# A change to a kernel

A Trainium2 kernel in Tile for eight cores. Each change is traced through the code before it is run; then its result is given, and at the end why.

## The inputs

From the reference program:

~~~python
kernel_name = 'mk_prb_d2_jaxref_r8_20e143'
~~~

The reference program's inputs, by name, type and shape, before any split over the cores:

~~~text
L0_attn_x: bfloat16 [16, 512, 128]
L0_attn_W_kv_down: bfloat16 [128, 128]
L0_attn_W_k_up: bfloat16 [128, 128]
L0_attn_W_v_up: bfloat16 [128, 128]
L0_attn_W_q: bfloat16 [128, 128]
L0_attn_W_q_rope: bfloat16 [128, 32]
L0_attn_W_k_rope: bfloat16 [128, 32]
L0_attn_W_o: bfloat16 [128, 128]
L0_ffn_norm_gamma: bfloat16 [128]
L0_ffn_slot_norm_gamma: bfloat16 [128]
L0_ffn_slot_embeds: bfloat16 [8, 64, 128]
L0_ffn_w1: bfloat16 [8, 128, 512]
L0_ffn_b1: bfloat16 [8, 512]
L0_ffn_w2: bfloat16 [8, 512, 128]
L0_ffn_b2: bfloat16 [8, 128]
L1_attn_w_kv_down: bfloat16 [128, 128]
L1_attn_w_kv_up: bfloat16 [128, 2048]
L1_attn_w_q: bfloat16 [128, 1024]
L1_attn_w_out: bfloat16 [1024, 128]
L1_ffn_gate_w: bfloat16 [16, 128]
L1_ffn_expert_bias: bfloat16 [16]
L1_ffn_w_gate: bfloat16 [16, 128, 128]
L1_ffn_w_up: bfloat16 [16, 128, 128]
L1_ffn_w_down: bfloat16 [16, 128, 128]
L1_ffn_shared_gate_w: bfloat16 [128, 128]
L1_ffn_shared_up_w: bfloat16 [128, 128]
L1_ffn_shared_down_w: bfloat16 [128, 128]
~~~

## The kernel

This version passes the check below.

~~~python
import numpy as np
import concourse.bass as bass
import concourse.tile as tile
from concourse import mybir
F32 = mybir.dt.float32
F16 = mybir.dt.float16
BF16 = mybir.dt.bfloat16
ALU = mybir.AluOpType
ACT = mybir.ActivationFunctionType
AX = mybir.AxisListType
def input_shard_spec():
    return {"L0_attn_x": (("core_a", "core_b", "hbm"), None, None)}
def _consts():
    import ml_dtypes
    p = np.arange(128)
    c = {}
    c["ident"] = np.eye(128)
    elo = np.zeros((128, 128)); ehi = np.zeros((128, 128))
    elo[p, p % 64] = 1; ehi[p, 64 + p % 64] = 1
    c["elo"] = elo; c["ehi"] = ehi
    r = (p % 64)[:, None]
    col = np.arange(64)[None, :]
    ehi[p % 64 == 63, 0:64] = 1; ehi[p % 64 == 63, 127] = 0
    c["mt"] = np.where((col > r) | (r == 63), -1e30, 0.0)
    slo = np.zeros((128, 128)); shi = np.zeros((128, 128))
    slo[p, p % 64] = 1; slo[p % 64 == 0, 64:] = 1; slo[p % 64 == 0, 0] = 0
    shi[p, 64 + p % 64] = 1
    c["slo"] = slo; c["shi"] = shi
    c["tt"] = np.where((r > col), -1e30, 0.0)
    c["tt0"] = np.where((r > col) | (r == 0), -1e30, 0.0)
    c["m0"] = np.where(col > r, -1e30, 0.0)
    sel = np.zeros((128, 4, 128))
    for i in range(4):
        sel[2 * i, i] = 1; sel[8 + 2 * i, i] = 1
        sel[64 + 2 * i + 1, i] = 1; sel[72 + 2 * i + 1, i] = 1
    c["sel"] = sel.reshape(128, 512)
    place = np.zeros((128, 4, 128))
    for s in range(4):
        for i in range(32):
            place[32 * s + i, s, i] = 1
    c["place"] = place.reshape(128, 512)
    esel = np.zeros((128, 512))
    for e in range(8):
        esel[e, 64 * e:64 * e + 64] = 1
    c["esel"] = esel
    offs, arrs, o = {}, [], 0
    for k, v in c.items():
        offs[k] = (o, v.shape[1]); arrs.append(v); o += v.shape[1]
    bf = np.concatenate(arrs, 1).astype(ml_dtypes.bfloat16)
    km = np.zeros((128, 12), np.float32)
    km[0:32] = 1
    for i in range(12):
        km[32 + 8 * i:40 + 8 * i, i] = 1
    inv = 1.0 / 10000.0 ** (np.arange(0, 32, 2, dtype=np.float32) / 32)
    fr = np.outer(np.arange(512, dtype=np.float32), inv).astype(np.float32)
    cs = np.cos(fr).T.astype(np.float32)
    sn = np.sin(fr).T.astype(np.float32)
    cos32 = np.concatenate([cs, cs], 0); sin32 = np.concatenate([-sn, sn], 0)
    cs16 = np.concatenate([np.tile(cos32, (4, 1)), np.tile(sin32, (4, 1))], 1).astype(np.float16)
    return bf, offs, cs16, km
def kernel(tc, ins, outs):
    from contextlib import ExitStack
    nc = tc.nc
    with ExitStack() as es:
        es.enter_context(nc.allow_low_precision(reason="fp16 intermediates"))
        k = Kernel()
        k.nc, k.tc = nc, tc
        k.I = {n: v[:] for n, v in ins.items()}
        k.out = outs[0][:]
        k.wp = es.enter_context(tc.sbuf_pool(name="w", bufs=1))
        k.sp = es.enter_context(tc.sbuf_pool(name="s", bufs=2))
        k.pp = es.enter_context(tc.sbuf_pool(name="pt", bufs=3))
        k.st_pool = es.enter_context(tc.psum_pool(name="st", bufs=2))
        k.g_pool = es.enter_context(tc.psum_pool(name="g", bufs=1))
        k.run()
SHARED = {"q10": "eet0", "q11": "eet1", "k10": "ee0", "k11": "ee1", "v10": "rawgu", "y10": "hT", "de": "hT", "vy11": "w12",
          "x1": "wkvu", "ln20xl": "ln10xl", "ln21xl": "ln10xr", "rawd": "yT1", "mine": "zz0", "every0": "eet0", "every1": "eet1", "wTd": "zz1"}
class Kernel:
    def W(self, shape, dt, name):
        return self.wp.tile(shape, dt, name=name, tag=SHARED.get(name, name))
    def G(self, shape=None, dt=F32, name=None):
        return self.g_pool.tile(shape or [128, 512], dt, name=name or "g", tag="s", bufs=4)
    def heat(self, tile, n, start=False):
        for _ in range(n):
            self.mm(tile[:, 288:512], self.ones16[:], self.hot[:], start, False)
    def S(self, shape, dt, name, bufs=None):
        return self.sp.tile(shape, dt, name=name, tag=name, bufs=bufs)
    def mm(self, o, l, r, start=True, stop=True):
        return self.nc.tensor.matmul(o, lhsT=l, rhs=r, start=start, stop=stop, skip_group_check=True)
    def copy(self, eng, o, i, mul=None):
        nc = self.nc
        if eng is nc.scalar:
            nc.scalar.copy(o, i) if mul is None else nc.scalar.mul(o, i, mul)
        else:
            eng.tensor_copy(o, i) if mul is None else eng.tensor_scalar(o, i, mul, None, ALU.mult)
    def C(self, k):
        o, n = self.offs[k]
        return self.cb[:, o:o + n]
    def pow_(self, o, i, n, half):
        self.last_pow = self.nc.gpsimd.tensor_tensor(o, i, self.powc[:, 8:8 + n] if half else self.powc[:, 0:n], ALU.pow)
    def transposes(self, srcs, o_psum, dt):
        for j, s in enumerate(srcs):
            self.nc.tensor.transpose(o_psum[:, j, :], s, self.id16[:] if dt == F16 else self.C("ident"))
    def load(self, name, shape, src, eng=None, dt=BF16):
        t = self.W(shape, dt, name)
        (eng or self.nc.sync).dma_start(out=t[:], in_=src)
        return t
    def const_loads(self):
        nc, W = self.nc, self.W
        bfc, self.offs, cs16, km = _consts()
        self.bf_d = nc.inline_tensor(bfc, name="cbf")
        self.cs_d = nc.inline_tensor(cs16, name="ccs")
        self.km_d = nc.inline_tensor(km, name="ckm")
        self.id16 = W([128, 128], F16, "id16")
        self.ones16 = W([128, 128], F16, "ones16")
        self.powc = W([128, 16], F32, "powc")
        nc.vector.memset(self.powc[:, 0:8], -0.5)
        nc.vector.memset(self.powc[:, 8:16], 0.5)
        nc.vector.memset(self.ones16[:], 1.0)
        self.hot = W([128, 224], F16, "hot")
        nc.gpsimd.memset(self.hot[:], 0.5)
        self.heat(self.G(name="heat"), 60, True)
        self.hls = [W([128, 4, 128], BF16, f"hl{j}") for j in range(2)]
        for h in self.hls:
            nc.gpsimd.memset(h[:], 0.0)
    def loads(self):
        nc, I, W, load = self.nc, self.I, self.W, self.load
        P = nc.gpsimd
        self.xt = load("xt", [128, 2, 4, 128], I["L0_attn_x"].rearrange("b (p t) d -> p b t d", t=4))
        self.cb = W([128, self.bf_d.shape[1]], BF16, "cb")
        nc.scalar.dma_start(out=self.cb[:], in_=self.bf_d[:])
        self.wkd = load("wkd", [128, 128], I["L0_attn_W_kv_down"])
        self.wku = load("wku", [128, 128], I["L0_attn_W_k_up"], nc.scalar)
        self.wkr = load("wkr", [128, 32], I["L0_attn_W_k_rope"])
        self.wqr = load("wqr", [128, 32], I["L0_attn_W_q_rope"])
        self.wq0 = load("wq0", [128, 128], I["L0_attn_W_q"])
        self.wvu = load("wvu", [128, 128], I["L0_attn_W_v_up"])
        self.cs = load("cs", [128, 1024], self.cs_d[:], None, F16)
        self.kmc = load("kmc", [128, 12], self.km_d[:], None, F32)
        self.slot = load("slot", [128, 4, 128], I["L0_ffn_slot_embeds"].rearrange("e s d -> (e s) d").rearrange("(t p) d -> p t d", p=128))
        self.gam = W([128, 2], BF16, "gam")
        nc.sync.dma_start(out=self.gam[:, 0:1], in_=I["L0_ffn_norm_gamma"].unsqueeze(1))
        nc.sync.dma_start(out=self.gam[:, 1:2], in_=I["L0_ffn_slot_norm_gamma"].unsqueeze(1))
        self.b1p = W([128, 512], BF16, "b1p")
        P.memset(self.b1p[:], 0.0)
        self.gwr = W([128, 128], BF16, "gwr")
        P.memset(self.gwr[:], 0.0)
        nc.sync.dma_start(out=self.b1p[0:8, :], in_=I["L0_ffn_b1"])
        self.w12 = W([128, 8192], BF16, "w12")
        self.w1 = self.w12[:, 0:4096].rearrange("p (e h) -> p e h", e=8)
        self.w2 = self.w12[:, 4096:8192].rearrange("p (e d) -> p e d", d=128)
        nc.sync.dma_start(out=self.w1, in_=I["L0_ffn_w1"].rearrange("e d h -> d e h"))
        nc.sync.dma_start(out=self.w2, in_=I["L0_ffn_w2"].rearrange("e (c p) d -> p (e c) d", p=128))
        self.b2bc = W([128, 4, 128], BF16, "b2bc")
        b2v = I["L0_ffn_b2"].rearrange("(j a) d -> a j d", a=2)
        for a in range(2):
            nc.sync.dma_start(out=self.b2bc[64 * a:64 * a + 64], in_=b2v[a].partition_broadcast(64))
        self.wo0 = load("wo0", [128, 128], I["L0_attn_W_o"])
        self.wkd1 = load("wkd1", [128, 128], I["L1_attn_w_kv_down"])
        self.wkvu = load("wkvu", [128, 2048], I["L1_attn_w_kv_up"])
        self.wq1 = load("wq1", [128, 1024], I["L1_attn_w_q"])
        nc.sync.dma_start(out=self.gwr[0:16, :], in_=I["L1_ffn_gate_w"])
        self.ebias = W([128, 16], BF16, "ebias")
        nc.sync.dma_start(out=self.ebias[:], in_=I["L1_ffn_expert_bias"].partition_broadcast(128))
        self.raw = {}
        for nm, k, sk in (("g", "w_gate", "shared_gate_w"), ("u", "w_up", "shared_up_w"), ("d", "w_down", "shared_down_w")):
            if nm == "g":
                rawgu = W([128, 2, 17, 128], BF16, "rawgu")
            t = W([128, 17, 128], BF16, "rawd") if nm == "d" else rawgu[:, "gu".index(nm)]
            nc.sync.dma_start(out=t[:, 0:16, :], in_=I["L1_ffn_" + k].rearrange("e i d -> i e d"))
            nc.sync.dma_start(out=t[:, 16, :], in_=I["L1_ffn_" + sk])
            self.raw[nm] = t
        self.wo1 = load("wo1", [128, 8, 128], I["L1_attn_w_out"].rearrange("(c p) d -> p c d", p=128))
    def prep_l0(self):
        nc, W, G, mm = self.nc, self.W, self.G, self.mm
        V, P = nc.vector, nc.gpsimd
        V.tensor_copy(self.id16[:], self.C("ident"))
        gp = G([128, 1, 128], BF16)
        self.transposes([self.wkd[:]], gp, BF16)
        wkT = W([128, 128], BF16, "wkT")
        V.tensor_copy(wkT[:], gp[:, 0, :])
        rsw = W([128, 4, 32], BF16, "rsw")
        for src, o in ((self.wqr, 0), (self.wkr, 2)):
            P.tensor_copy(rsw[:, o, :], src[:])
            P.tensor_copy(rsw[:, o + 1, 0:16], src[:, 16:32])
            P.tensor_copy(rsw[:, o + 1, 16:32], src[:, 0:16])
        g0 = G()
        mm(g0[:, 0:128], wkT[:], self.wku[:])
        mm(g0[:, 256:320], wkT[:], rsw[:, 2:4, :].rearrange("p a b -> p (a b)"))
        mm(g0[:, 128:256], wkT[:], self.wvu[:])
        self.wzq = W([128, 2, 128], F16, "wzq")
        self.wzk = W([128, 2, 128], F16, "wzk")
        V.memset(self.wzq[:], 0.0)
        V.memset(self.wzk[:], 0.0)
        wr = self.wr = W([128, 2, 2, 32], F16, "wr")
        for ab in range(2):
            P.tensor_copy(wr[:, ab, 0, :], rsw[:, ab, :])
        V.tensor_copy(wr[:, :, 1, :], g0[:, 256:320].rearrange("p (a r) -> p a r", a=2))
        P.tensor_copy(self.wzq[:, 0, 32:128], self.wq0[:, 0:96])
        P.tensor_copy(self.wzq[:, 1, 32:64], self.wq0[:, 96:128])
        V.tensor_copy(self.wzk[:, 0, 32:128], g0[:, 0:96])
        V.tensor_copy(self.wzk[:, 1, 32:64], g0[:, 96:128])
        self.wv0 = W([128, 128], F16, "wv0")
        V.tensor_copy(self.wv0[:], g0[:, 128:256])
    def prep_l1(self):
        nc, W, G, mm = self.nc, self.W, self.G, self.mm
        gp = G([128, 2, 128], BF16)
        self.transposes([self.wkd1[:], self.gwr[:]], gp, BF16)
        wkT1 = W([128, 2, 128], BF16, "wkT1")
        nc.vector.tensor_copy(wkT1[:], gp[:])
        self.gwT = wkT1[:, 1, 0:16]
        self.wkv = W([128, 2048], F16, "wkv")
        for j in range(4):
            yield
            g = G()
            mm(g[:], wkT1[:, 0, :], self.wkvu[:, 512 * j:512 * j + 512])
            nc.vector.tensor_copy(self.wkv[:, 512 * j:512 * j + 512], g[:])
    def prep_ffn(self, nm):
        G = self.G
        t = self.W([128, 17, 128], BF16, "wT" + nm)
        for c0 in range(0, 17, 8):
            n = min(8, 17 - c0)
            g = G([128, 8, 128], BF16)
            self.transposes([self.raw[nm][:, c0 + j, :] for j in range(n)], g, BF16)
            self.nc.vector.tensor_copy(t[:, c0:c0 + n, :], g[:, 0:n, :])
            self.wT[nm] = t
            yield
    def stats(self, mv, srcs):
        V = self.nc.vector
        for t, src in enumerate(srcs):
            stt = self.S([128, 6], F32, "bst", 4)
            V.bn_stats(stt[:], src)
            V.bn_aggr(mv[:, t, :], stt[:])
    def norm_in(self):
        nc, W = self.nc, self.W
        V, P, A = nc.vector, nc.gpsimd, nc.scalar
        mv = W([128, 8, 2], F32, "lmv")
        sq = W([128, 16], F32, "lsq")
        rstd = W([128, 8], F32, "lrstd")
        xl = W([128, 2, 4, 128], F16, "ln10xl")
        for b in range(2):
            bs = slice(4 * b, 4 * b + 4)
            self.stats(mv[:, bs], [self.xt[:, b, t, :] for t in range(4)])
            V.tensor_scalar(sq[:, bs], mv[:, bs, 1], 1e-5, None, ALU.add)
            A.activation(sq[:, bs], sq[:, bs], ACT.Sqrt)
            V.reciprocal(rstd[:, bs], sq[:, bs])
            for t in range(4):
                V.tensor_scalar(xl[:, b, t, :], self.xt[:, b, t, :], mv[:, 4 * b + t, 0:1], rstd[:, 4 * b + t:4 * b + t + 1], ALU.subtract, ALU.mult)
            self.xlT.append(self.transposed(xl[:, b], f"xlT{b}", A, True))
        A.activation(sq[:, 8:16], mv[:, :, 1], ACT.Sqrt, scale=128.0)
        n1 = W([128, 8], F32, "ln1")
        P.tensor_tensor(n1[:], sq[:, 8:16], rstd[:], ALU.mult)
        sc = W([128, 8], F32, "lsc")
        V.tensor_scalar(sc[:], n1[:], 1e-12, None, ALU.max)
        V.reciprocal(sc[:], sc[:])
        xr = W([128, 2, 4, 128], F16, "ln10xr")
        for b in range(2):
            for t in range(4):
                P.tensor_scalar(xr[:, b, t, :], xl[:, b, t, :], sc[:, 4 * b + t:4 * b + t + 1], float(128 ** 0.5), ALU.mult, ALU.mult)
        self.xr = [xr[:, b] for b in range(2)]
    def layernorm(self, src, pfx):
        nc, W = self.nc, self.W
        V = nc.vector
        mv = W([128, 4, 2], F32, pfx + "mv")
        self.stats(mv, [src[:, t, :] for t in range(4)])
        ve = W([128, 4], F32, pfx + "ve")
        V.tensor_scalar(ve[:], mv[:, :, 1], 1e-5, None, ALU.add)
        rstd = W([128, 4], F32, pfx + "rstd")
        self.pow_(rstd[:], ve[:], 4, False)
        xl = W([128, 4, 128], F16, pfx + "xl")
        for t in range(4):
            V.tensor_scalar(xl[:, t, :], src[:, t, :], mv[:, t, 0:1], rstd[:, t:t + 1], ALU.subtract, ALU.mult)
        return xl
    def transposed(self, src, name, eng, natural):
        g = self.G([128, 4, 128], F16)
        self.transposes([src[:, t, :] for t in range(4)], g, F16)
        o = self.W([128, 512], F16, name)
        if natural:
            self.copy(eng, o.rearrange("d (p t) -> d t p", t=4), g[:])
        else:
            self.copy(eng, o[:], g.rearrange("d t p -> d (t p)"))
        return o
    def slots_stats(self):
        nc, W = self.nc, self.W
        P, A = nc.gpsimd, nc.scalar
        smv = W([128, 4, 2], F32, "smv")
        self.stats(smv, [self.slot[:, t, :] for t in range(4)])
        sn2 = W([128, 4], F32, "sn2")
        P.tensor_tensor(sn2[:], smv[:, :, 0], smv[:, :, 0], ALU.mult)
        P.tensor_tensor(sn2[:], sn2[:], smv[:, :, 1], ALU.add)
        self.sni = W([128, 4], F32, "sni")
        last = A.activation(self.sni[:], sn2[:], ACT.Sqrt, scale=128.0)
        warm = W([128, 1], F32, "warm")
        self.after(A.activation(warm[:], self.powc[:, 0:1], ACT.Exp), last)
    def slots_norm(self):
        nc, W = self.nc, self.W
        V, P = nc.vector, nc.gpsimd
        sni = self.sni
        V.tensor_scalar(sni[:], sni[:], 1e-12, None, ALU.max)
        V.reciprocal(sni[:], sni[:])
        snh = W([128, 4, 128], F16, "snh")
        for t in range(4):
            V.tensor_scalar(snh[:, t, :], self.slot[:, t, :], sni[:, t:t + 1], None, ALU.mult)
        gamf = self.gamf = W([128, 2], F32, "gamf")
        V.tensor_copy(gamf[:], self.gam[:])
        gg = W([128, 1], F32, "gg")
        V.scalar_tensor_tensor(gg[:], gamf[:, 0:1], float(128 ** 0.5), gamf[:, 1:2], ALU.mult, ALU.mult)
        gsn = self.G([128, 4, 128], F16)
        self.transposes([snh[:, t, :] for t in range(4)], gsn, F16)
        self.snT = W([128, 512], F16, "snT")
        V.tensor_scalar(self.snT[:], gsn.rearrange("p t q -> p (t q)"), gg[:], None, ALU.mult)
    def rope(self):
        W, V = self.W, self.nc.vector
        gA, gB = self.G(), self.G()
        for b in range(2):
            for ab, g in ((0, gA), (1, gB)):
                self.mm(g[64 * b:64 * b + 64, :], self.wr[:, ab].rearrange("p a r -> p (a r)"), self.xlT[b][:])
        ra = W([128, 512], F16, "ra")
        rb = W([128, 512], F16, "rb")
        self.rp = W([128, 512], F16, "rope")
        V.tensor_tensor(ra[:], gA[:], self.cs[:, 0:512], ALU.mult)
        V.tensor_tensor(rb[:], gB[:], self.cs[:, 512:1024], ALU.mult)
        V.tensor_tensor(self.rp[:], ra[:], rb[:], ALU.add)
    def l0_proj(self, b):
        W, V, A, P, mm = self.W, self.nc.vector, self.nc.scalar, self.nc.gpsimd, self.mm
        zz = W([128, 2, 2, 512], F16, f"zz{b}")
        kms = []
        v = W([128, 4, 16, 9], F16, f"v0{b}")
        P.memset(v[:, :, :, 8:9], 1.0)
        self.pr[b] = (zz, kms, v)
        for z in range(2):
            for s, w in ((1, self.wzk), (0, self.wzq)):
                g = self.G()
                mm(g[:], w[:, z, :], self.xlT[b][:], True, False)
                mm(g[:], self.C("place")[:, 128 * (2 * b + s):128 * (2 * b + s) + 128], self.rp[:], False, True)
                self.copy(V if s or b else A, zz[:, z, s, :], g[:])
                yield
            for h in range(12 * z, 16 if z else 12):
                if h % 8 == 0:
                    kms.append(self.pp.tile([128, 8, 512], F16, name="km", tag="cbc", bufs=4))
                o, m = kms[h // 8][:, h % 8, :], self.kmc[:, h % 12:h % 12 + 1]
                if b and h % 2:
                    P.tensor_scalar(o, zz[:, z, 1, :], m, 0.0, ALU.mult, ALU.add)
                else:
                    V.tensor_scalar(o, zz[:, z, 1, :], m, None, ALU.mult)
                if h % 4 == 3:
                    yield
            if z == 0:
                g = self.G()
                for t in range(4):
                    mm(g[:, 128 * t:128 * t + 128], self.xlT[b][:, 128 * t:128 * t + 128], self.wv0[:])
                V.tensor_copy(v[:, :, :, 0:8], g.rearrange("p (t h d) -> p t h d", t=4, h=16))
                yield
    def att_max(self, M, q, k, i, half=True):
        mm, V, C = self.mm, self.nc.vector, self.C
        rows = [slice(0, 64), slice(64, 128)]
        for parts in (((3, 0),), ((2, 0),), ((1, 0), (0, 256))):
            gs = [self.G(name="S") for _ in rows]
            for qb, o in parts:
                n = 128 * (qb + 1)
                for a, g in enumerate(gs):
                    r = rows[a] if half else slice(0, 128)
                    mm(g[:, o:o + n], q[a][r, 128 * qb:128 * qb + 128], k[a][r, 0:n], o == 0, False)
            for sel, m, d in (("elo", "m0", 128), ("ehi", "mt", 64)):
                for g, r in zip(gs, rows):
                    for qb, o in parts:
                        e = o + 128 * (qb + 1) - d
                        mm(g[:, e:e + 64], C(sel)[r, :], C(m)[r, :], False, d == 64)
            for a, g in enumerate(gs):
                for qb, o in parts:
                    V.tensor_reduce(M[:, qb, 2 * i + a:2 * i + a + 1], g[:, o:o + 128 * (qb + 1)], AX.X, ALU.max, negate=True)
            yield
    def att_mT(self, M):
        P = self.nc.gpsimd
        self.hi = getattr(self, "hi", 0) + 1
        hl = self.hls[self.hi % 2]
        V = self.nc.vector
        V.tensor_copy(hl[:, :, 0:8], M[:])
        V.tensor_tensor(hl[:, :, 8:16], M[:], hl[:, :, 0:8], ALU.subtract)
        V.tensor_copy(hl[:, :, 64:80], hl[:, :, 0:16])
        g = self.G([128, 4, 128], BF16, name="gmT")
        self.transposes([hl[:, t, :] for t in range(4)], g, BF16)
        mT = self.S([128, 512], BF16, "mT")
        V.tensor_copy(mT[:], g.rearrange("p t q -> p (t q)"))
        return mT
    def att_exp(self, q, k, i, mT, scale, half=True):
        mm, C = self.mm, self.C
        dt = F16 if mT is not None else BF16
        pt = self.pp.tile([128, 2, 10, 128], dt, name="pt", tag="pt")
        rows = [slice(0, 64), slice(64, 128)]
        for base, parts in ((0, ((0, 0),)), (4, ((1, 0), (3, 384))), (8, ((2, 0),))):
            stp = self.st_pool.tile([128, 2, 512], F32, name="st", tag="st")
            sts = [stp[:, a, :] for a in range(2)]
            w = sum(512 - 128 * kb for kb, _ in parts)
            for kb, o in parts:
                n = 512 - 128 * kb
                for a, st in enumerate(sts):
                    r = rows[a] if half else slice(0, 128)
                    mm(st[:, o:o + n], k[a][r, 128 * kb:128 * kb + 128], q[a][r, 128 * kb:512], o == 0, mT is None)
            if mT is not None:
                for kb, o in parts:
                    n = 512 - 128 * kb
                    for st, r in zip(sts, rows):
                        mm(st[:, o:o + n], C("sel")[r, 128 * i:128 * i + 128], mT[r, 128 * kb:512], False, False)
                for sel, m, d in (("slo", "tt0", 0), ("shi", "tt", 64)):
                    for st, r in zip(sts, rows):
                        for kb, o in parts:
                            mm(st[:, o + d:o + d + 64], C(sel)[r, :], C(m)[r, :], False, d == 64)
            nb = w // 128
            ex = self.nc.scalar.activation(pt[:, :, base:base + nb, :], stp[:, :, 0:w].rearrange("p a (j q) -> p a j q", q=128), ACT.Exp, scale=scale)
            self.after(ex, *self.gelus)
            self.exps.append(ex)
            if mT is None:
                d = pt[:, :, base:base + nb:3, :] if nb == 4 and base else pt[:, :, base:base + 1, :]
                self.nc.gpsimd.affine_select(out=d, in_=d, pattern=[[0, 2], [0, d.shape[2]], [1, 128]],
                                             compare_op=ALU.is_ge, fill=0.0, base=0, channel_multiplier=-1)
            yield pt
    PB = (0, 4, 8, 7)
    def pv(self, o, pt, a, vt, h, first):
        for qb in range(4):
            for kb in range(qb + 1):
                self.mm(o[:, qb, :], pt[:, a, self.PB[kb] + qb - kb, :], vt[:, kb, h, :], first, qb == 3 and kb == 3)
                first = False
    def l0_attn(self, b, zz, kms, v, safe, z):
        if z == 0:
            self.ys[b] = self.W([128, 4, 16, 8], F16, f"y0{b}")
        y = self.ys[b]
        prev = None
        mT = None
        q = lambda i: [zz[:, (8 * z + 2 * i + a) // 12, 0, :] for a in range(2)]
        k = lambda i: [kms[z][:, 2 * i + a, :] for a in range(2)]
        if safe:
            M = self.S([128, 4, 8], F32, "M")
            for i in range(4):
                yield from self.att_max(M, q(i), k(i), i, False)
            mT = self.att_mT(M)
        for i in range(4):
            for c, pt in enumerate(self.att_exp(q(i), k(i), i, mT, float(40 ** -0.5), False)):
                if prev and c < 2:
                    self.l0_pv(b, y, v, prev, c)
                yield
            prev = (pt, z, i)
        for a in range(2):
            self.l0_pv(b, y, v, prev, a)
            yield
    def l0_pv(self, b, y, v, prev, a):
        V = self.nc.vector
        pt, z, i = prev
        if i == 0 and a == 0:
            self.acc0 = self.G(name="acc0")
        acc = self.acc0[:, 0:288].rearrange("p (t h d) -> p t h d", t=4, h=8)
        self.pv(acc[:, :, 2 * i + a, :], pt, a, v, 8 * z + 2 * i + a, i == 0 and a == 0)
        if i == 3 and a == 1:
            rc = self.RC[:, 2 * b + z]
            V.reciprocal(rc, acc[:, :, :, 8:9])
            V.tensor_tensor(y[:, :, 8 * z:8 * z + 8, :], acc[:, :, :, 0:8], rc.to_broadcast([128, 4, 8, 8]), ALU.mult)
    def moe_side(self, b, side):
        mm, V, A = self.mm, self.nc.vector, self.nc.scalar
        l, r = (self.snT, self.xrT[b]) if side == 0 else (self.xrT[b], self.snT)
        if side == 0 and b == 0:
            self.de = self.W([128, 2, 4, 512], F16, "de")
        if side == 0:
            self.ee[b] = self.W([128, 2, 4, 512], F16, f"ee{b}")
        e = self.de[:, b] if side == 0 else self.W([128, 4, 512], F16, f"eet{b}")
        st = self.S([128, 4, 2], F32, "mst", 4)
        dg = self.S([128, 4, 128], F16, "mdg", 2)
        for k in range(4):
            g = self.G()
            mm(g[:], l[:, 128 * k:128 * k + 128], r[:])
            V.tensor_reduce(st[:, k, 0:1], g[:], AX.X, ALU.max, negate=True)
            self.exps.append(A.activation(e[:, k, :], g[:], ACT.Exp, bias=st[:, k, 0:1], accum_out=st[:, k, 1:2]))
            yield
        yield "half"
        V.reciprocal(st[:, :, 1], st[:, :, 1])
        for k in range(4):
            V.tensor_scalar(dg[:, k, :], self.id16[:], st[:, k, 1:2], None, ALU.mult)
        yield
        for t in range(4):
            g = self.G()
            for k in range(4):
                mm(g[:, 128 * k:128 * k + 128], e[:, k, 128 * t:128 * t + 128], dg[:, k, :], k == 0, k == 3)
            self.copy(A if t % 2 and side == 0 else V, self.ee[b][:, side, t, :], g[:])
            yield
        if side == 0:
            gs = self.G()
            for t in range(4):
                mm(gs[:], self.xr[b][:, t, :], self.ee[b][:, 0, t, :], t == 0, t == 3)
            V.tensor_scalar(self.slT[:, b, :], gs[:], self.gamf[:, 0:1], None, ALU.mult)
            yield
    def moe_h(self, b):
        for c in range(4):
            g = self.G()
            self.mm(g[:], self.b1p[:, 128 * c:128 * c + 128], self.C("esel"), True, False)
            for e in range(8):
                self.mm(g[:, 64 * e:64 * e + 64], self.w1[:, e, 128 * c:128 * c + 128], self.slT[:, b, 64 * e:64 * e + 64], False, e == 7)
            ge = self.nc.scalar.activation(self.hT[:, c, b, :], g[:], ACT.Gelu)
            if not self.gelus:
                self.pre = list(self.exps)
            self.after(ge, *self.pre)
            self.gelus.append(ge)
            yield
    def moe_eo(self, b):
        g = self.G([128, 4, 128])
        for a in range(2):
            for j in range(4):
                e = 2 * j + a
                yield
                for c in range(4):
                    self.mm(g[64 * a:64 * a + 64, j, :], self.hT[:, c, b, 64 * e:64 * e + 64], self.w2[:, 4 * e + c, :], c == 0, c == 3)
        self.nc.vector.tensor_tensor(self.eo[:, b], g[:], self.b2bc[:], ALU.add)
    def l0_out(self, b):
        V, mm = self.nc.vector, self.mm
        y, e2, x1 = self.ys[b], self.ee[b][:, 1], self.x1
        g = self.G([128, 4, 128], F16)
        self.transposes([y[:, t].rearrange("p h d -> p (h d)") for t in range(4)], g, F16)
        yT = self.W([128, 512], F16, f"yT0{b}")
        V.tensor_copy(yT[:], g.rearrange("d t p -> d (t p)"))
        yTs = yT.rearrange("d (p t) -> d t p", t=4)
        yield
        g = self.G([128, 4, 128])
        for t in range(4):
            for j in range(4):
                mm(g[:, t, :], e2[:, j, 128 * t:128 * t + 128], self.eo[:, b, j, :], t == 0 and j == 0, False)
            mm(g[:, t, :], yTs[:, t, :], self.wo0[:], False, t == 3)
        V.tensor_tensor(x1[:, b], self.xt[:, b], g[:], ALU.add)
        yield
    def ln2(self, b):
        l = self.layernorm(self.x1[:, b], f"ln2{b}")
        yield
        g = self.G([128, 4, 128], F16)
        self.transposes([l[:, t, :] for t in range(4)], g, F16)
        self.nc.vector.tensor_copy(self.xn1T[:, b].rearrange("d (p t) -> d t p", t=4), g[:])
        yield
    def routing(self, b):
        nc, S = self.nc, self.S
        V, A, P = nc.vector, nc.scalar, nc.gpsimd
        xs = self.xn1T[:, b].rearrange("d (p t) -> d t p", t=4)
        g = self.G([128, 4, 16])
        for t in range(4):
            self.mm(g[:, t, :], xs[:, t, :], self.gwT)
        s = S([128, 4, 16], F32, "rs")
        self.after(A.activation(s[:], g[:], ACT.Exp, scale=-1.0), *self.gelus[-1:])
        yield
        V.tensor_scalar(s[:], s[:], 1.0, None, ALU.add)
        V.reciprocal(s[:], s[:])
        se = S([128, 4, 16], F32, "rse")
        V.tensor_tensor(se[:], s[:], self.ebias[:].unsqueeze(1).to_broadcast([128, 4, 16]), ALU.add)
        mr = S([128, 4, 16], F32, "rmr")
        for t in range(4):
            m8 = S([128, 8], F32, "m8")
            V.max(m8[:], se[:, t, :])
            V.match_replace(mr[:, t, :], m8[:], se[:, t, :], -1e30)
            if t % 2:
                yield
        V.tensor_tensor(mr[:], mr[:], se[:], ALU.not_equal)
        V.tensor_tensor(s[:], s[:], mr[:], ALU.mult)
        sm = S([128, 4], F32, "rsm")
        V.tensor_reduce(sm[:], s[:], AX.X, ALU.add)
        V.reciprocal(sm[:], sm[:])
        cw = S([128, 4, 16], F16, "rcw")
        V.scalar_tensor_tensor(cw[:], s[:], 2.826, sm[:].unsqueeze(2).to_broadcast([128, 4, 16]), ALU.mult, ALU.mult)
        yield
        gt = self.G([128, 4, 128], F16)
        for t in range(4):
            nc.tensor.transpose(gt[0:16, t, :], cw[:, t, :], self.id16[:])
        cT = S([16, 512], F16, "rcT")
        V.tensor_copy(cT.rearrange("e (p t) -> e t p", t=4), gt[0:16])
        nc.sync.dma_start(out=self.cd[b], in_=cT[:])
    def scale_inputs(self, b, hh):
        nc = self.nc
        t = self.xc[b][hh] = self.pp.tile([128, 8, 512], F16, name="cbc", tag="cbc", bufs=4)
        nc.sync.dma_start(out=t[:], in_=self.cd[b][8 * hh:8 * hh + 8, :].partition_broadcast(128))
        for e in range(8):
            self.after(nc.gpsimd.tensor_tensor(t[:, e, :], t[:, e, :], self.xn1T[:, b], ALU.mult), self.last_pow)
            yield
    def l1_proj(self, b):
        W, mm, A = self.W, self.mm, self.nc.scalar
        x = self.xn1T[:, b]
        q = W([128, 8, 512], F16, f"q1{b}")
        k = W([128, 8, 512], F16, f"k1{b}")
        if b == 0:
            v = W([128, 4, 16, 65], F16, "v10")
            y = W([128, 4, 16, 64], F16, "y10")
        else:
            vy = W([128, 8256], F16, "vy11")
            v = vy[:, 0:4160].rearrange("p (t h d) -> p t h d", t=4, h=16)
            y = vy[:, 4160:8256].rearrange("p (t h d) -> p t h d", t=4, h=16)
        self.nc.gpsimd.memset(v[:, :, :, 64:65], 1.0)
        V = self.nc.vector
        self.qkvy[b] = (q, k, v, y)
        for p in range(8):
            g = self.G()
            mm(g[:], self.wq1[:, 128 * p:128 * p + 128], x)
            self.copy(A, q[:, p, :], g[:], 0.125)
            g = self.G()
            mm(g[:], self.wkv[:, 128 * p:128 * p + 128], x)
            self.copy(V if p % 2 or b == 0 else A, k[:, p, :], g[:])
            yield
        for t in range(4):
            for hh in range(2):
                g = self.G()
                mm(g[:], x[:, 128 * t:128 * t + 128], self.wkv[:, 1024 + 512 * hh:1536 + 512 * hh])
                self.copy(V if hh or (t % 2 and b == 0) else A, v[:, t, 8 * hh:8 * hh + 8, 0:64], g.rearrange("p (h d) -> p h d", d=64))
            yield
    def l1_max(self, b, p0, p1):
        q, k, v, y = self.qkvy[b]
        M = self.S([128, 4, 8], F32, "M")
        if p1 - p0 < 4:
            self.nc.gpsimd.memset(M[:], 0.0)
        for p in range(p0, p1):
            yield from self.att_max(M, [q[:, p, :]] * 2, [k[:, p, :]] * 2, p - p0)
        mT = self.att_mT(M)
        for p in range(p0, p1):
            self.mTs[b, p] = (mT, p - p0)
        yield
    def l1_exp(self, b):
        for p in range(8):
            while (b, p) not in self.mTs:
                yield
            q, k, v, y = self.qkvy[b]
            mT, i = self.mTs[b, p]
            for c, pt in enumerate(self.att_exp([q[:, p, :]] * 2, [k[:, p, :]] * 2, i, mT, 1.0)):
                if self.prev and c < 2:
                    self.l1_pv(c)
                yield
            self.prev = (pt, b, p)
    def l1_pv(self, a):
        V, A = self.nc.vector, self.nc.scalar
        pt, b, p = self.prev
        q, k, v, y = self.qkvy[b]
        h = 2 * p + a
        acc = self.G([128, 4, 65], name="acc")
        self.pv(acc, pt, a, v, h, True)
        rc = self.S([128, 4, 1], F32, "rc1", 4)
        V.reciprocal(rc[:], acc[:, :, 64:65])
        if (b == 0 or p < 3) and (a or p % 2):
            for t in range(4):
                A.activation(y[:, t, h, :], acc[:, t, 0:64], ACT.Copy, scale=rc[:, t, :])
        else:
            V.tensor_tensor(y[:, :, h, :], acc[:, :, 0:64], rc[:].to_broadcast([128, 4, 64]), ALU.mult)
    def l1_out(self, b):
        nc, mm = self.nc, self.mm
        y = self.qkvy[b][3].rearrange("p t h d -> p t (h d)")
        yT = self.W([128, 8, 512], F16, "yT1")
        for t in range(4):
            g = self.G([128, 8, 128], F16)
            self.transposes([y[:, t, 128 * c:128 * c + 128] for c in range(8)], g, F16)
            self.copy(nc.scalar if t % 2 else nc.vector, yT[:, :, 128 * t:128 * t + 128], g[:])
            yield
        go = self.G([128, 4, 128])
        yield
        yTs = yT.rearrange("d c (p t) -> d c t p", t=4)
        for t in range(4):
            for c in range(8):
                mm(go[:, t, :], yTs[:, c, t, :], self.wo1[:, c, :], c == 0, c == 7)
            yield
        nc.vector.tensor_tensor(self.x1[:, b], self.x1[:, b], go[:], ALU.add)
    def ffn(self, b):
        mm, V, A = self.mm, self.nc.vector, self.nc.scalar
        x = self.xn1T[:, b]
        acc = self.G([128, 4, 128], name="accf")
        def down(e, h):
            hs = h.rearrange("i (p t) -> i t p", t=4)
            for t in range(4):
                mm(acc[:, t, :], hs[:, t, :], self.wT["d"][:, e, :], e == 0 and t == 0, e == 16)
        pend = []
        for e in range(17):
            if e % 3 < 2:
                st = self.st_pool.tile([128, 2, 512], F32, name="stf", tag="st")
                gt, ut = st[:, 0, :], st[:, 1, :]
            else:
                gt, ut = self.G(name="fg")[:], self.G(name="fu")[:]
            mm(gt, self.wT["g"][:, e, :], x)
            mm(ut, self.wT["u"][:, e, :], self.xc[b][e // 8][:, e % 8, :] if e < 16 else x)
            sg = self.S([128, 512], F16, "sg", 2)
            si = A.activation(sg[:], gt, ACT.Silu)
            self.after(si, *self.exps[-8:])
            h = self.S([128, 512], F16, "hf", 3)
            V.tensor_tensor(h[:], sg[:], ut, ALU.mult)
            pend.append((e, h))
            if len(pend) > 2:
                down(*pend.pop(0))
            yield
        for a in pend:
            down(*a)
        V.tensor_tensor(self.mine[:, b], acc[:], self.x1[:, b], ALU.add)
        yield
    def stage_a(self, safe):
        nc, W = self.nc, self.W
        self.loads()
        self.xl, self.xr, self.xlT, self.xrT = [], [], [], []
        self.exps, self.gelus = [], []
        self.ys, self.ee, self.qkvy, self.mTs = {}, {}, {}, {}
        self.pr, self.mx = {}, {}
        self.prep_l0()
        self.norm_in()
        self.slots_stats()
        self.rope()
        weave, seq = self.weave, self.seq
        weave((self.l0_proj(0), 1))
        self.slots_norm()
        for b in range(2):
            self.xrT.append(self.transposed(self.xr[b], f"xrT{b}", nc.vector, False))
        self.slT = W([128, 2, 512], F16, "slT")
        self.eo = W([128, 2, 4, 128], F16, "eo")
        def l0_both(b):
            for z in range(2):
                yield from self.l0_attn(b, *self.pr[b], safe, z)
        D0, D1, E0, E1 = [self.moe_side(b, s) for s in range(2) for b in range(2)]
        def half(g):
            for x in g:
                if x == "half":
                    return
                yield
        weave((seq(half(D0), half(D1), D0, half(E0), D1, half(E1)), 2, 200), (l0_both(0), 3), (seq(self.prep_l1(), self.prep_ffn("g"), self.prep_ffn("u")), 1))
        weave((self.l0_proj(1), 1))
        self.hT = W([128, 4, 2, 512], F16, "hT")
        with self.prio(300):
            weave((self.moe_h(0), 1))
        with self.prio(600):
            weave((self.moe_h(1), 1))
            weave((seq(self.moe_eo(0), self.moe_eo(1)), 3), (seq(E0, E1), 1))
        self.x1 = W([128, 2, 4, 128], F32, "x1")
        weave((l0_both(1), 2), (seq(self.l0_out(0), self.ln2(0), self.l1_proj(0)), 2, 400))
        weave((self.l1_max(0, 0, 2), 1))
        weave((seq(self.l0_out(1), self.ln2(1)), 1, 2000))
        self.prev = None
        def scaled(b):
            self.xc[b] = []
            for hh in range(2):
                self.xc[b].append(None)
                yield from self.scale_inputs(b, hh)
        weave((self.l1_exp(0), 1),
              (seq(self.l1_max(0, 2, 4), self.l1_max(0, 4, 6), self.l1_proj(1), self.l1_max(0, 6, 8), self.l1_max(1, 0, 4), self.l1_max(1, 4, 8)), 1),
              (seq(self.routing(0), self.prep_ffn("d"), self.routing(1)), -6))
        weave((self.l1_exp(1), 1), (scaled(0), 1), (self.l1_out(0), -4), (scaled(1), -12))
        for a in range(2):
            self.l1_pv(a)
    def weave(self, *specs):
        live = [[sp[0], sp[1], sp[2] if len(sp) > 2 else 0] for sp in specs]
        while live:
            for e in list(live):
                if e[1] < 0:
                    e[1] = e[1] + 1 or 1
                    continue
                for _ in range(e[1]):
                    with self.prio(e[2]):
                        done = next(e[0], "end") == "end"
                    if done:
                        live.remove(e)
                        break
    def prio(self, n):
        from contextlib import nullcontext
        return self.tc.high_priority(offset=n) if n else nullcontext()
    def after(self, inst, *firsts):
        for f in firsts:
            self.tc.add_manual_dep(inst.ins, f.ins.name, mybir.DependencyInfo(mybir.DependencyClass.NoSync, mybir.DependencyReason.DATA), reason="ACT table")
    @staticmethod
    def seq(*gens):
        for g in gens:
            yield from g
    @staticmethod
    def call(*fs):
        for f, *a in fs:
            f(*a)
            yield
    def check_flag(self):
        W, V = self.W, self.nc.vector
        mx = W([128, 2], F32, "flmx")
        rcv = self.RC.rearrange("p a t h o -> p (a t h o)")
        V.tensor_reduce(mx[:, 0:1], rcv, AX.X, ALU.max)
        V.tensor_reduce(mx[:, 1:2], rcv, AX.X, ALU.min)
        V.tensor_scalar(mx[:, 0:1], mx[:, 0:1], 1e30, None, ALU.is_lt)
        V.tensor_scalar(mx[:, 1:2], mx[:, 1:2], 1e-30, None, ALU.is_gt)
        ok = W([128, 1], F16, "flok")
        V.tensor_tensor(ok[:], mx[:, 0:1], mx[:, 1:2], ALU.mult)
        g = self.G([128, 1])
        self.mm(g[0:1, :], self.ones16[:, 0:1], ok[:])
        fl = W([1, 1], mybir.dt.int32, "flag")
        V.tensor_scalar(fl[:], g[0:1, :], FLAG_AT, None, ALU.is_lt)
        return fl
    def run(self):
        nc, tc, W = self.nc, self.tc, self.W
        self.const_loads()
        self.wT, self.xc = {}, {}
        self.RC = W([128, 4, 4, 8, 1], F32, "RC")
        self.xn1T = W([128, 2, 512], F16, "xn1T")
        self.cd = [nc.dram_tensor(f"cd{b}", [16, 512], F16)[:] for b in range(2)]
        self.stage_a(False)
        self.mine = W([128, 2, 4, 128], BF16, "mine")
        self.weave((self.ffn(0), 1), (self.l1_out(1), 1))
        self.weave((self.ffn(1), 1))
        ev = [W([128, 8, 512], BF16, f"every{b}") for b in range(2)]
        with tc.collective(replica_groups=[list(range(8))], shared_outs=[e[:] for e in ev], sems=2) as cc:
            for b in range(2):
                cc.remote_dma_broadcast_einops(ev[b][:], self.mine[:, b].rearrange("p t d -> p (t d)"), remote_sem=cc.sems[b], repeat="R p f -> S p R f")
            for b in range(2):
                cc.wait_inc(cc.sems[b], 16, acquire=[ev[b][:]])
                nc.sync.dma_start(out=self.out.rearrange("(r c) (p t) d -> c p r (t d)", c=2, t=4)[b], in_=ev[b][:])
FLAG_AT = 127.5
~~~

## The check

Each version is built for the chip and then run in the instruction-level simulator with its race detector on. The run must end, and the outputs must be finite and agree with the reference within bounds. A version can fail by a data race, a semaphore race, a deadlock, NaN or inf, wrong values, a read of memory that it has not written, or a refusal by the build. The simulator fills memory that was never written with NaN and refuses most reads of bytes that still belong to an earlier tile. Tile gives a tile its slot at its first write; tiles of one tag take their slots in the order in which the code first writes them, while other ready work may be reordered; a deadlock over slots is found when the kernel is built.

## Change 1, to the kernel above

~~~diff
--- before.py
+++ after.py
@@ -79,7 +79,8 @@
     def W(self, shape, dt, name):
         return self.wp.tile(shape, dt, name=name, tag=SHARED.get(name, name))
     def G(self, shape=None, dt=F32, name=None):
-        return self.g_pool.tile(shape or [128, 512], dt, name=name or "g", tag="s", bufs=4)
+        acc = (name or "").startswith("acc")
+        return self.g_pool.tile(shape or [128, 512], dt, name=name or "g", tag="acc" if acc else "s", bufs=1 if acc else 3)
     def heat(self, tile, n, start=False):
         for _ in range(n):
             self.mm(tile[:, 288:512], self.ones16[:], self.hot[:], start, False)
@@ -119,7 +120,7 @@
         nc.vector.memset(self.ones16[:], 1.0)
         self.hot = W([128, 224], F16, "hot")
         nc.gpsimd.memset(self.hot[:], 0.5)
-        self.heat(self.G(name="heat"), 60, True)
+        self.heat(self.G(name="accheat"), 60, True)
         self.hls = [W([128, 4, 128], BF16, f"hl{j}") for j in range(2)]
         for h in self.hls:
             nc.gpsimd.memset(h[:], 0.0)
@@ -540,7 +541,6 @@
             self.mm(g[:, t, :], xs[:, t, :], self.gwT)
         s = S([128, 4, 16], F32, "rs")
         self.after(A.activation(s[:], g[:], ACT.Exp, scale=-1.0), *self.gelus[-1:])
-        yield
         V.tensor_scalar(s[:], s[:], 1.0, None, ALU.add)
         V.reciprocal(s[:], s[:])
         se = S([128, 4, 16], F32, "rse")
@@ -550,8 +550,6 @@
             m8 = S([128, 8], F32, "m8")
             V.max(m8[:], se[:, t, :])
             V.match_replace(mr[:, t, :], m8[:], se[:, t, :], -1e30)
-            if t % 2:
-                yield
         V.tensor_tensor(mr[:], mr[:], se[:], ALU.not_equal)
         V.tensor_tensor(s[:], s[:], mr[:], ALU.mult)
         sm = S([128, 4], F32, "rsm")
@@ -566,6 +564,7 @@
         cT = S([16, 512], F16, "rcT")
         V.tensor_copy(cT.rearrange("e (p t) -> e t p", t=4), gt[0:16])
         nc.sync.dma_start(out=self.cd[b], in_=cT[:])
+        yield
     def scale_inputs(self, b, hh):
         nc = self.nc
         t = self.xc[b][hh] = self.pp.tile([128, 8, 512], F16, name="cbc", tag="cbc", bufs=4)
@@ -573,9 +572,8 @@
         for e in range(8):
             self.after(nc.gpsimd.tensor_tensor(t[:, e, :], t[:, e, :], self.xn1T[:, b], ALU.mult), self.last_pow)
             yield
-    def l1_proj(self, b):
-        W, mm, A = self.W, self.mm, self.nc.scalar
-        x = self.xn1T[:, b]
+    def l1_alloc(self, b):
+        W = self.W
         q = W([128, 8, 512], F16, f"q1{b}")
         k = W([128, 8, 512], F16, f"k1{b}")
         if b == 0:
@@ -586,9 +584,12 @@
             v = vy[:, 0:4160].rearrange("p (t h d) -> p t h d", t=4, h=16)
             y = vy[:, 4160:8256].rearrange("p (t h d) -> p t h d", t=4, h=16)
         self.nc.gpsimd.memset(v[:, :, :, 64:65], 1.0)
-        V = self.nc.vector
         self.qkvy[b] = (q, k, v, y)
-        for p in range(8):
+    def l1_qk(self, b, p0, p1):
+        mm, V, A = self.mm, self.nc.vector, self.nc.scalar
+        x = self.xn1T[:, b]
+        q, k, v, y = self.qkvy[b]
+        for p in range(p0, p1):
             g = self.G()
             mm(g[:], self.wq1[:, 128 * p:128 * p + 128], x)
             self.copy(A, q[:, p, :], g[:], 0.125)
@@ -596,11 +597,17 @@
             mm(g[:], self.wkv[:, 128 * p:128 * p + 128], x)
             self.copy(V if p % 2 or b == 0 else A, k[:, p, :], g[:])
             yield
+    def l1_v(self, b):
+        mm, V, A = self.mm, self.nc.vector, self.nc.scalar
+        x = self.xn1T[:, b]
+        q, k, v, y = self.qkvy[b]
         for t in range(4):
             for hh in range(2):
                 g = self.G()
                 mm(g[:], x[:, 128 * t:128 * t + 128], self.wkv[:, 1024 + 512 * hh:1536 + 512 * hh])
                 self.copy(V if hh or (t % 2 and b == 0) else A, v[:, t, 8 * hh:8 * hh + 8, 0:64], g.rearrange("p (h d) -> p h d", d=64))
+            if t == 3:
+                self.vs.add(b)
             yield
     def l1_max(self, b, p0, p1):
         q, k, v, y = self.qkvy[b]
@@ -615,7 +622,7 @@
         yield
     def l1_exp(self, b):
         for p in range(8):
-            while (b, p) not in self.mTs:
+            while (b, p) not in self.mTs or (p and b not in self.vs):
                 yield
             q, k, v, y = self.qkvy[b]
             mT, i = self.mTs[b, p]
@@ -721,19 +728,30 @@
             weave((self.moe_h(1), 1))
             weave((seq(self.moe_eo(0), self.moe_eo(1)), 3), (seq(E0, E1), 1))
         self.x1 = W([128, 2, 4, 128], F32, "x1")
-        weave((l0_both(1), 2), (seq(self.l0_out(0), self.ln2(0), self.l1_proj(0)), 2, 400))
-        weave((self.l1_max(0, 0, 2), 1))
-        weave((seq(self.l0_out(1), self.ln2(1)), 1, 2000))
-        self.prev = None
+        self.prev, self.vs = None, set()
+        def chain(b):
+            yield from self.l0_out(b)
+            yield from self.ln2(b)
+            self.l1_alloc(b)
         def scaled(b):
             self.xc[b] = []
             for hh in range(2):
                 self.xc[b].append(None)
                 yield from self.scale_inputs(b, hh)
-        weave((self.l1_exp(0), 1),
-              (seq(self.l1_max(0, 2, 4), self.l1_max(0, 4, 6), self.l1_proj(1), self.l1_max(0, 6, 8), self.l1_max(1, 0, 4), self.l1_max(1, 4, 8)), 1),
-              (seq(self.routing(0), self.prep_ffn("d"), self.routing(1)), -6))
-        weave((self.l1_exp(1), 1), (scaled(0), 1), (self.l1_out(0), -4), (scaled(1), -12))
+        weave((l0_both(1), 2), (seq(chain(0), self.l1_qk(0, 0, 8), self.l1_v(0)), 2, 400))
+        qk, mx = self.l1_qk, self.l1_max
+        c1, r0, r1 = chain(1), self.routing(0), self.routing(1)
+        def some(g, n):
+            for _ in range(n):
+                with self.prio(1000):
+                    next(g, None)
+                yield
+        weave((mx(0, 0, 2), 1))
+        weave((seq(self.l1_exp(0), self.l1_exp(1)), 1),
+              (seq(some(c1, 2), mx(0, 2, 4), some(c1, 9), some(r0, 1), mx(0, 4, 6), qk(1, 0, 2), some(r0, 9), mx(0, 6, 8), qk(1, 2, 4), mx(1, 0, 2),
+                   self.l1_v(1), mx(1, 2, 4), qk(1, 4, 6), some(r1, 1), mx(1, 4, 6), qk(1, 6, 8), some(r1, 9), mx(1, 6, 8), self.prep_ffn("d"), self.l1_out(0)), 1))
+        weave((scaled(0), 1))
+        weave((scaled(1), 1))
         for a in range(2):
             self.l1_pv(a)
     def weave(self, *specs):
~~~

### Trace

1. The diff, hunk by hunk.
 - `G`: names beginning with "acc" go to tag "acc" with bufs=1, all others to tag "s" with bufs=3 (was "s" with 4).
 - `const_loads`: the heat tile becomes "accheat".
 - `routing`: three `yield` places go, one is added after the DMA to `cd[b]`.
 - `l1_proj` becomes `l1_alloc` (tiles q1, k1, v/y, ones column), `l1_qk(b,p0,p1)` and `l1_v(b)`; `l1_v` adds b to `self.vs`.
 - `l1_exp`: also waits for `b in self.vs` when p>0.
 - `stage_a`: the tail weave is rebuilt with `chain`, `some`, one long sequence, and `scaled(0)`, `scaled(1)` afterwards.

2. PSUM space. An `st` tile of [128,2,512] fp32 takes 4 KiB, two banks; bufs=2 makes four. Tag "s" has three banks and "acc" one. The sum is eight banks of 2 KiB, which matches the eight per partition in the Trainium skill's PSUM page. The largest acc tile is [128,512] fp32, exactly one bank; [128,4,65] is 1040 bytes. It fits.

3. Does a single "acc" slot deadlock? It does not if each tile has its last access in the code before the next tile's first write. "accheat" has 60 matmuls and no reader, all early. "acc0" is created at `if i == 0 and a == 0` and last read at `if i == 3 and a == 1`; `l0_attn` drains both halves before z=1 starts, and batch 1 comes in a later weave. "acc" in `l1_pv` is made, written and read in one call without a yield. "accf" in `ffn(0)` is first written when `pend` exceeds two and read at the end; the last `self.l1_pv(a)` precedes `ffn(0)`, and `ffn(1)` follows in its own weave. At most one is live.

4. Do three "s" slots suffice? Counting tiles live in code order: `att_max` holds two and reduces both before its yield. `rope` holds two. `moe_eo` holds one across yields, beside one from `moe_side`. `ffn(0)` with e%3==2 holds "fg" and "fu", both consumed before the yield, while `l1_out(1)` holds `go` across yields: 2+1=3. In the long sequence `l1_out(0)` is the only user of "s", since `l1_exp` takes only `st` and "acc". In `routing`, `g` is read by the Exp directly and `gt` is copied before the yield. The maximum is exactly three, and every release depends on earlier code only.

5. Accumulation bits. `l1_pv` starts with `first=True`; `acc0` has start only on its first matmul; `accf` has it at `e == 0 and t == 0`. The PSUM page says that a first matmul with the flag clears the bank's bits over the written quadrants, and that later ones overwrite where the bit is clear. Each tile owns its bank, so stale bits from heat matter nowhere: the first matmul of each spans all 128 output partitions.

6. Generators of batch 1. `chain(1)` has two yields in `l0_out`, two in `ln2`, then `l1_alloc`. `some(c1, 2)` runs `l0_out(1)`; `some(c1, 9)` runs the two `ln2` steps, and its third `next` runs `l1_alloc(1)` and ends. `qk(1, 0, 2)` comes later, so `self.qkvy[1]` and `xn1T[:, 1]` exist. The generator calls in the argument list run nothing eagerly. The `with self.prio(1000)` in `some` closes before its yield, so no priority leaks.
 `routing` has two yields left: `some(r0, 1)` reaches the one after `cw`, `some(r0, 9)` issues the DMA and ends. The same holds for r1, so both `cd` writes precede `scaled`.

7. Rounds of the main weave. `mx` over two pairs takes 3+3+1=7 steps, the mT entry being set in the seventh. Cumulative ends: c1 2, mx(0,2,4) 9, c1 18, r0 19, mx(0,4,6) 26, qk 28, r0 37, mx(0,6,8) 44, qk 46, mx(1,0,2) 53, l1_v 57, mx(1,2,4) 64, qk 66, r1 67, mx(1,4,6) 74, qk 76, r1 85, mx(1,6,8) 92, prep_ffn("d") 95, then `l1_out(0)` from 96.
 `l1_exp` comes first in each round: p0,p1 in rounds 1–6; p2,p3 in 10–15; p4,p5 in 27–32; p6,p7 in 45–50; batch 1 p0 in 54–56; p1 from 58; p2,p3 in 65–70; p4,p5 in 75–80; p6,p7 in 93–98.

8. Does `l1_out(0)` read y before it is written? Its last heads come from `l1_pv` for (0,7), which runs during (1,0) at c=0 and 1, rounds 54 and 55. `l1_out(0)` begins at 96. It reads written data.

9. Does `l1_pv` for batch 1 read `v` too early? p=0 passes the new gate without v, but `l1_pv` then works on (0,7), whose v was finished by `self.l1_v(0)` in the earlier weave. The first use of batch 1's v is at p=1, and `(p and b not in self.vs)` holds it until after round 57. The gate closes this.

10. "mT" has two slots; would three be live? The writes fall at rounds 9, 26, 44, 53, 64, 74 and 92; the readers end at 15, 32, 50, 60, 70, 80 and 98. No more than one is unread at each new write. "M" and the two `hls` are consumed in `att_mT`. The memset of M for pairs is written by GpSimd to SBUF, which is legal, and columns 4–7 are thereby defined.

11. Shared SBUF tags. k11 takes ee1, last read by `l0_out(1)`, which comes before `l1_alloc(1)` and the first k write. q11 takes eet1, read last in E1. vy11 takes w12, read last in `moe_eo`. ln21xl takes ln10xr, whose readers in `moe_side` are done. yT1 shares with rawd: `prep_ffn("d")` ends at 95, before `l1_out(0)` writes yT1. wTd takes zz1 after `l0_both(1)` ended. cbc has four slots, and the four km tiles are finished before `scaled`. Orders all close.

12. Manual dependencies. `scale_inputs` points at `last_pow`, from `ln2(1)`, emitted earlier. `routing` points at a Gelu, and Silu at `exps[-8:]`, all earlier. No edge points forward, so priority 1000 cannot make a cycle.

13. Weighing. No fault was found on the printed lines. The riskiest new access is tag "s" at exactly three live tiles in `ffn(0)` with `l1_out(1)`; it closes because "fg" and "fu" are consumed by `si = A.activation(sg[:], gt, ACT.Silu)` and the following multiply before the yield. Next is `l1_out(0)` reading y, closed by the round count in step 8. The forecast is a pass.

Verdict before the run: it passes the check (chance of passing: 91 in 100).

### Result

The version passed the check.

## Why change 1 passed

A near version read memory that it had not written, or went out of bounds:

~~~text
concourse.bass_interp.WorkerFailure: Worker process crashed during simulation: 1 (exit code 1), 2 (exit code 1), 3 (exit code 1), 4 (exit code 1), 5 (exit code 1), 6 (exit code 1), 7 (exit code 1), 8 (exit code 1)
Worker 1 raised RuntimeError: Attempt to read data for sbuf tensor vy11_1826 (id: 151) accessed memory that's potentially conflicting with
- w12_214 (line 80, id: 28)
~~~

From that version to this one (the hunks that bear on the fault; 6 others are left out):

~~~diff
--- before.py
+++ after.py
@@ -608,4 +607,6 @@
                 mm(g[:], x[:, 128 * t:128 * t + 128], self.wkv[:, 1024 + 512 * hh:1536 + 512 * hh])
                 self.copy(V if hh or (t % 2 and b == 0) else A, v[:, t, 8 * hh:8 * hh + 8, 0:64], g.rearrange("p (h d) -> p h d", d=64))
+            if t == 3:
+                self.vs.add(b)
             yield
     def l1_max(self, b, p0, p1):
@@ -622,5 +623,5 @@
     def l1_exp(self, b):
         for p in range(8):
-            while (b, p) not in self.mTs:
+            while (b, p) not in self.mTs or (p and b not in self.vs):
                 yield
             q, k, v, y = self.qkvy[b]
@@ -728,5 +729,5 @@
             weave((seq(self.moe_eo(0), self.moe_eo(1)), 3), (seq(E0, E1), 1))
         self.x1 = W([128, 2, 4, 128], F32, "x1")
-        self.prev = None
+        self.prev, self.vs = None, set()
         def chain(b):
             yield from self.l0_out(b)
~~~

The place most easily broken is the first PV of batch 1. `l1_alloc(1)` writes only the ones column, `v[:, :, :, 64:65]`. That first write gives `vy11` the slot of `w12`, while columns 0 to 63 wait for `l1_v(1)`, one `t` per round over four rounds. `l1_pv` reads all four `t` blocks.

In the near version the gate is only `while (b, p) not in self.mTs`. Its weave is not printed; the count that follows takes `l1_v(1)` to come straight after `mx(1, 0, 2)`, as it does here. `mx(1, 0, 2)` sets both (1,0) and (1,1), so `l1_exp` takes p=0 in the next three rounds. In the fourth it reaches p=1 and calls `l1_pv` for (1,0). `l1_exp` stands first in the round, so this PV is coded ahead of the `t == 3` writes of that same round. The message names a read of `vy11` that meets `w12`; the `t=3` block is the likely read.

Here `self.vs.add(b)` runs only after the last block, and `(p and b not in self.vs)` makes p=1 wait. `mx(1, 0, 2)` ends in round 53, `l1_v(1)` fills 54 to 57, and p=1 starts in 58.

The deciding rule comes from the statement of the check and the message: bytes not yet rewritten still belong to the earlier tile. The other new risk, three "s" slots, holds because "fg" and "fu" are consumed before the yield while `go` keeps the third.

On a chip. No chip run of this version is shown, and a pass in the simulator leaves that open.

The trace in hindsight. The forecast was right. Step 9 decided it, with the rounds of step 7: the gate holds p=1 until all four blocks of batch 1's `v` are written. A recount of step 7 gives the same rounds. Step 13 names tag "s" as the riskiest access and leaves this gate out of its ranking, though step 9 had closed it.

Step 1 is false in "three `yield` places go": two `yield` statements are removed from `routing`, which together ran three times per call. Step 6 uses the correct remainder of two yields. Step 4 is false as worded in calling `l1_out(0)` the only user of "s" in the long sequence: `mx`, `qk`, `l1_v`, the routing and `prep_ffn` take tiles from `G` there too. Its count stands, because these run one after another and `l1_exp`, woven beside them, takes no "s" tile.

The pass settles, for the simulator, the single "acc" slot of step 3, the three "s" slots of step 4 and the shared tags of step 11.

To carry over. When a projection is split so that attention may start before its values are written, count rounds to the first PV, and check that the gate covers every block of the value tile, since an early ones-column write already claims the slot.
